# A change to a kernel

A Trainium2 kernel in raw Bass. Each change is traced through the code before it is run; then its result is given, and at the end why.

## The inputs

From the reference program:

~~~python
kernel_name = 'mk_seq_postln_d1_jaxref_r4_8f460c'
~~~

The reference program's inputs, by name, type and shape:

~~~text
L0_attn_x: float32 [1, 4096, 256]
L0_attn_Wd_q_w: float32 [256, 128]
L0_attn_Wd_q_b: float32 [128]
L0_attn_Wu_q_w: float32 [128, 256]
L0_attn_Wu_q_b: float32 [256]
L0_attn_Wq_r_w: float32 [128, 256]
L0_attn_Wq_r_b: float32 [256]
L0_attn_Wk_r_w: float32 [256, 256]
L0_attn_Wk_r_b: float32 [256]
L0_attn_Wd_kv_w: float32 [256, 128]
L0_attn_Wd_kv_b: float32 [128]
L0_attn_Wu_k_w: float32 [128, 256]
L0_attn_Wu_k_b: float32 [256]
L0_attn_Wu_v_w: float32 [128, 256]
L0_attn_Wu_v_b: float32 [256]
L0_attn_Wo_w: float32 [256, 256]
L0_attn_Wo_b: float32 [256]
L0_ffn_weight_int8: int8 [256, 256]
L0_ffn_weight_scale: float32 [256, 1]
L0_ffn_bias: float32 [256]
~~~

## The kernel

This version passes the check below. Parts that the changes do not touch are left out, as marked.

~~~python
import numpy as np
import concourse.bass as bass
from concourse import mybir
from contextlib import ExitStack
S = 4096
D = 256
DQ = 128
H = 16
HD = D // H
EPS = 1e-5
SCALE = 1.0 / float(np.sqrt(np.float32(H + DQ + DQ)))
CH = 512
NCH = S // CH
HALF = S // 2
TH = HALF // 128
NT = 2 * H
PAIRS = NT // 2
KT = S // 128
QB = HALF // CH
BATCHES1 = ((TH, 22), (22, 28), (28, KT))
BATCHES2 = ((0, 12), (12, 22), (22, KT))
UPPER = KT // 2
BY_VECTOR = (15, 30, 31)
FIRST_BY_VECTOR = (15,)
SLOTS, SLOT = 3, 2
BANKS = (6, 7)
RING = 24
def by_vector(t):
    return BY_VECTOR if t else FIRST_BY_VECTOR
def head_blocks(t):
    low, high = ([kt for kt in half if kt not in by_vector(t)] for half in (range(UPPER), range(UPPER, KT)))
    both = min(len(low), len(high))
    blocks = [b for n in range(both) for j in range(QB) for b in ((low[n], j), (high[n], j))]
    return blocks + [(kt, j) for kt in low[both:] + high[both:] for j in range(QB)]
HEAD_BLOCKS = [head_blocks(t) for t in range(NT)]
GROUPS = [(t, blocks[n:n + SLOT]) for t, blocks in enumerate(HEAD_BLOCKS) for n in range(0, len(blocks), SLOT)]
STEPS_ALL = len(GROUPS)
HEAD_STEP = [next(g for g, (of, _) in enumerate(GROUPS) if of == t) for t in range(NT)] + [STEPS_ALL]
TILES = [(t, kt) for t in range(NT) for kt in by_vector(t)]
CYCLES = len(TILES)
PLACE = {(t, kt, j): (g * SLOT + k) % RING for g, (t, blocks) in enumerate(GROUPS) for k, (kt, j) in enumerate(blocks)}
LAG = 4
VALUE_PHASES = (0, 1, 2)
BLOCK_PHASES = (2, 1)
FIRST_BLOCKS = 14
BEFORE = 3
BEHIND = 4
VECTOR_LATE = 4
URGENT = 4
def value_steps(t):
    length = HEAD_STEP[t + 1] - HEAD_STEP[t]
    steps = []
    for k in range(KT):
        s = HEAD_STEP[t] + LAG + k * length // KT
        s = max(s, steps[-1] + 1 if steps else 0)
        while s % SLOTS not in VALUE_PHASES:
            s += 1
        steps.append(min(s, STEPS_ALL))
    return steps
VALUE_STEPS = [value_steps(t) for t in range(NT)]
TURN = [steps[0] for steps in VALUE_STEPS] + [STEPS_ALL]
def make_block_steps():
    steps = []
    for t in range(NT):
        first = TURN[t] + BEHIND if t else 0
        last = TURN[t + 1] - BEFORE if t + 1 < NT else STEPS_ALL - 20
        n = FIRST_BLOCKS if t == 0 else len(BY_VECTOR) * QB
        n = min(n, QB * CYCLES - len(steps))
        for k in range(n):
            s = first + (last - first) * k // (n - 1)
            s += s % SLOTS not in BLOCK_PHASES and k < n - 1
            steps.append(s)
    return steps
BLOCK_STEP = make_block_steps()
assert BLOCK_STEP == sorted(BLOCK_STEP) and len(BLOCK_STEP) == QB * CYCLES
COPY_AFTER = {FIRST_BLOCKS - 1 + len(BY_VECTOR) * QB * t: t for t in range(NT - 1)}
COPY_BLOCK = {t: n for n, t in COPY_AFTER.items()}
def value_bank(t):
    return BANKS[(t + 1) % 2]
def block_bank(n):
    return BANKS[sum(n > of for of in COPY_AFTER) % 2]
# ... lines 82 to 98 left out
VALUES = make_values()
VALUE_ORDER = [v for at in VALUES for v in at]
assert [t for t, _ in VALUE_ORDER] == [t for t in range(NT) for _ in range(KT)]
VALUE_COUNT = {v: n + 1 for n, v in enumerate(VALUE_ORDER)}
def ring_need(g):
    before = g - RING // SLOT
    return max(VALUE_COUNT[GROUPS[before][0], kt] for kt, _ in GROUPS[before][1]) if before >= 0 else 0
HK = 3 * HD
PROJECT_CYCLE = next(c for c in range(CYCLES) if BLOCK_STEP[QB * c + QB - 1] >= HEAD_STEP[TH + 1])
PROJECT_STEP = {min(BLOCK_STEP[QB * (PROJECT_CYCLE + n) + QB - 1] + 3, BLOCK_STEP[QB * (PROJECT_CYCLE + n + 1)] - 1): n for n in range(TH)}
STATS_BLOCK = QB * (PROJECT_CYCLE + TH)
NORM_BLOCK = STATS_BLOCK + TH + 12
def project_bank(n):
    return block_bank(QB * (PROJECT_CYCLE + n) + QB - 1)
OT = value_bank(0)
HALF_CH = NCH // 2
DKV, DQ_, KR_, UK_, KHI, QR_, UQ_, QHI = range(8)
K_GROUPS, Q_GROUPS = (DKV, KR_, UK_, KHI), (DQ_, QR_, UQ_, QHI)
def make_products():
    order = [("p", c, e) for c in range(HALF_CH) for e in range(8)]
    late = range(HALF_CH, NCH)
    order.append(("p", HALF_CH, DKV))
    for c in late:
        order += [("p", c, KR_)] + [("p", c + 1, DKV)] * (c + 1 < NCH) + [("p", c, DQ_), ("p", c, UK_), ("p", c, KHI)]
    for c in late:
        order += [("p", c, QR_), ("p", c, UQ_), ("p", c, QHI)]
    return order + [("v", 0, n) for n in range(KT // 2)]
PRODUCTS = make_products()
DONE = {p: n + 1 for n, p in enumerate(PRODUCTS)}
EARLY_PRODUCTS = 8 * HALF_CH
LATE_BANKS = 5
PRODUCT_BANK = {p: n % 8 if n < EARLY_PRODUCTS else (n - EARLY_PRODUCTS) % LATE_BANKS for n, p in enumerate(PRODUCTS)}
BANK_BEFORE = {p: max((q for q in PRODUCTS[:n] if PRODUCT_BANK[q] == PRODUCT_BANK[p]), key=DONE.get, default=None)
               for n, p in enumerate(PRODUCTS)}
Q_LENGTH_BANKS, K_LENGTH_BANK, SMALL_BANK = (5, 6), 6, 7
PARTS = [(c, n) for c in range(HALF_CH) for n in "kq"] + [(c, "k") for c in range(HALF_CH, NCH)] \
    + [(c, "q") for c in range(HALF_CH, NCH)]
ROTATED = {p: 3 * (n + 1) for n, p in enumerate(PARTS)}
TABLES = list(range(NCH)) + list(range(HALF_CH, NCH))
def tables_of(c, n):
    return c if n == "k" or c < HALF_CH else c + HALF_CH
def make_slots():
    slots, passed = {}, {}
    for c, n in PARTS:
        slot = ("k" if c >= NCH - 2 else n), c % 2
        before = passed.setdefault(slot, [])
        slots[c, n] = slot, len(before), (before[-1] if before else None)
        before.append((c, n))
    return slots
SLOT_OF = make_slots()
SLOT_PARTS = {slot: sum(of == slot for of, _, _ in SLOT_OF.values()) for slot, _, _ in SLOT_OF.values()}
def make_vector_steps():
    steps = []
    for c in range(HALF_CH):
        steps += [(name, c, n) for name in ("add", "high") for n in "kq"]
        steps += [("square", c, n) for n in "kq"] + [("low", c, n) for n in "kq"]
    for n in "kq":
        steps += [(name, c, n) for c in range(HALF_CH, NCH) for name in ("add", "high", "square", "low")]
    return steps
STEP = {p: n + 1 for n, p in enumerate(make_vector_steps())}
assert len(PROJECT_STEP) == TH and NORM_BLOCK + TH + 8 < QB * CYCLES
KR = 6 * HD
KM = KR + 3
K_SCALE = 2.0 ** 6
Q_SCALE = float(np.float32(SCALE / np.log(2.0) * 2.0 ** 8))
UNIT = 2.0 ** 14
EXP_SCALE = float(np.float32(np.log(2.0) / UNIT))
SHIFT_K = -(2.0 ** 7)
LOWEST = -126.0 * UNIT
TO_BITS = 2.0 ** 23 / UNIT
LEAD = 0.013534166053898067
POLY = [float(np.float32(c / LEAD)) for c in
        (0.50996422, 0.31201605, 0.16661336, -0.0021252)]
V_SCALE = float(np.float32(LEAD / 2))
THETA = (np.float32(10000.0) ** (np.float32(-2.0) * np.arange(D // 2, dtype=np.float32))
         / np.float32(D // 2)).astype(np.float32)
TURNED = 32
assert not THETA[TURNED // 2:].any()
FRACTION = 0.55
SUM_LOW = 2.0 ** -88
SUM_HIGH = 2.0 ** 90
SHIFT_MOST = 126.0 / (1.0 - FRACTION) * FRACTION * UNIT / -SHIFT_K
SQUARE_MOST = 6.0e4 ** 2
MAGIC = 1.5 * 2.0 ** 23
W_DQ, W_DKV, W_KR, W_UK, W_QR, W_UQ, W_UV, W_O, W_END = np.cumsum(
    [0, 2 * DQ, 2 * DQ, 2 * D, D, D, D, D, 2 * D]).tolist()
B_DQ, B_DKV, B_KR, B_UK, B_QR, B_UQ, B_UV, B_END = 0, 1, 2, 4, 6, 8, 10, 12
def build(nc, xT_d, x_d, w_d, bias_d, rows_d, tab_d, sel_d, ident_d, w8_d, out_d,
# ... lines 187 to 191 left out
    ALU = mybir.AluOpType
    ACT = mybir.ActivationFunctionType
    AX = mybir.AxisListType.X
    ds = bass.ds
    ctx = ExitStack()
    with ctx:
        def sb(name, shape, dt):
            return ctx.enter_context(nc.sbuf_tensor(name, shape, dt))
        def sem(name):
            return ctx.enter_context(nc.semaphore(name))
        def dram(name, shape, dt):
            return nc.dram_tensor(name, shape, dt).ap()
# ... lines 204 to 263 left out
        arena = sb("arena", [128, 30 * 1024], fp32)
        def cut(at, shape, dt=fp32):
            n = int(np.prod(shape)) // (2 if dt in (bf16, fp16) else 1)
            a = arena[:, at:at + n]
            if dt != fp32:
                a = a.bitcast(dt)
            if len(shape) == 2:
                a = a.rearrange("p (a b) -> p a b", b=shape[1])
            return a
        K1 = 1024
        C = {n: [cut((2 * m + p) * K1, (2, CH)) for p in range(2)] for m, n in enumerate("kq")}
        A = {n: [cut(4 * K1 + (2 * m + p) * CH, (CH,)) for p in range(2)] for m, n in enumerate("kq")}
        B = {n: [cut(6 * K1 + (2 * m + p) * CH, (CH,))[0:TURNED, :] for p in range(2)] for m, n in enumerate("kq")}
# ... lines 277 to 281 left out
        V = arena[:, 22 * K1:30 * K1].rearrange("p (h t r) -> p h t r", h=H, r=HD)
        RING_A, RING_B = 24, 5
        def ring(at, n=1):
            if at < RING_A:
                return arena[:, at * CH:(at + n) * CH]
            return pool_a[:, (RING_B + at - RING_A) * CH:(RING_B + at - RING_A + n) * CH]
# ... lines 288 to 292 left out
        Y = cut(22 * K1, (KT, D))
# ... lines 294 to 296 left out
        Z = [ctkv[:, :].rearrange("p (t n) -> p t n", n=D), cut(4 * K1, (TH, D))]
# ... lines 298 to 308 left out
        AGAIN = [(half, cc, n) for half in range(2) for cc in range(HALF_CH) for n in "kq"]
        thirds = [cut(7 * K1 + n * CH, (2, CH), bf16) for n in range(3)]
        def heads_out(half, k, at, n, rows=slice(0, 128)):
            if half == 0:
                return ctkv[rows, k * HALF + at:k * HALF + at + n]
            return (pool_a[:, 5 * CH:5 * CH + HALF], bits)[k][rows, at:at + n]
        PS = ctx.enter_context(nc.psum_tensor("PS", [128, 8 * CH], fp32))
        def bank(b, n=1):
            return PS[:, b * CH:(b + n) * CH]
# ... lines 318 to 324 left out
        s_swap = {n: [sem(f"{n}_swapped{p}") for p in range(2)] for n in "kq"}
        s_rope = sem("rope_products")
        s_dve = sem("vector_step")
        s_parts = {n: [sem(f"{n}_parts_out{p}") for p in range(2)] for n in "kq"}
# ... lines 329 to 338 left out
        s_m = sem("shifts_out")
# ... lines 340 to 406 left out
        fast, full = Attention("a_"), Attention("f_")
# ... lines 408 to 416 left out
        NSTEP = 7
        def load_stack(sp, s, t, par):
            h = t % H
            for half in range(2):
                low = 64 * half
                for at, first, n in ((0, 0, 2), (2, 0, 1)):
                    sp.dma_start(Kst[par][low + HD * at:low + HD * (at + n), :],
                                 k_rows[first:first + n, ds(h, 1), :, half * HALF:(half + 1) * HALF]
                                 .rearrange("a h r c -> (a h) r c")).then_inc(s, 16)
                for at, first, n in ((0, 0, 1), (1, 0, 2)):
                    sp.dma_start(Qst[par][low + HD * at:low + HD * (at + n), :],
                                 q_rows[first:first + n, ds(t, 1), :, :]
                                 .rearrange("a h r c -> (a h) r c")).then_inc(s, 16)
        def load_shift(sp, s, t, par):
            for half in range(2):
                sp.dma_start(Qst[par][64 * half + HK:64 * half + HK + 1, :], m_rows[ds(t, 1), :]).then_inc(s, 16)
        STACK_INC = 10 * 16
        NOT_FIRST = [kt for kt in BY_VECTOR if kt not in FIRST_BY_VECTOR]
        assert NOT_FIRST == list(range(KT - len(NOT_FIRST), KT))
        ONES_ALL = 3 + len(by_vector(0)) + len(by_vector(1)) + 1
        def load_values(sp, s, t, par):
            sp.dma_start(Vh[par][:, :, 0:HD],
                         v_dram[ds(t % H, 1), :, :].rearrange("a p (t r) -> (a p) t r", r=HD)).then_inc(s, 16)
        def load_thirds(sp, s, t):
            h = t % H
            def head_rows(src, at, first, n, copies):
                part = src[first:first + n, ds(at, 1), :, :].rearrange("a h r c -> (a h) r c")
                return part if n == copies else part.broadcast_to([copies, HD, part.shape[2]])
            first = 0
            for n in (3, 2, 1):
                sp.dma_start(K3[HD * first:HD * (first + n), :], head_rows(k3_rows, h, 0, n, n)).then_inc(s, 16)
                sp.dma_start(Q3[HD * first:HD * (first + n), :], head_rows(q3_rows, t, 3 - n, 1, n)).then_inc(s, 16)
                first += n
        def store_head(sp, a, t, count, par):
            sp.wait_ge(a.norm, NORM0 + NSTEP * count + 5)
            for j in range(QB):
                sp.dma_start(o_rows[ds(t, 1), :, j * CH:(j + 1) * CH].rearrange("a r c -> (a r) c"),
                             o_norm[par][32 * j:32 * j + HD, :]).then_inc(a.out[par], 16)
        def attention_sync(sp, a, first, end):
            for t in range(first, end):
                par = t % 2
                sp.wait_ge(a.qk, QK0 + HEAD_STEP[t + 1])
                load_stack(sp, a.stack[par], t + 2, par)
                load_shift(sp, a.stack[par], t + 2, par)
                store_head(sp, a, t, t, par)
                load_values(sp, a.vh[par], t + 2, par)
        def load_heads(sp, a, half, parts, until):
            for par in range(2):
                sp.wait_ge(a.out[par], 1 + 16 * QB * until // 2)
            for k, rows in parts:
                sp.dma_start(heads_out(half, k, 0, HALF, rows),
                             o_dram[half, k * 128 + rows.start:k * 128 + rows.stop, :]).then_inc(a.heads[half], 16)
        EVERY, MOST = slice(0, 128), slice(0, 128 - 2 * HD)
        def last_heads(sp, a):
            for par in range(2):
                first = 128 - (2 - par) * HD
                sp.wait_ge(a.norm, NORM0 + NSTEP * (NT - 2 + par) + 5)
                for j in range(QB):
                    sp.dma_start(heads_out(1, 1, j * CH, CH, slice(first, first + HD)),
                                 o_norm[par][32 * j:32 * j + HD, :]).then_inc(a.last, 16)
        def attention_tensor(pe, a, behind_first):
            def score_block(out, par, kt, j):
                low = 64 * (kt // UPPER)
                at = kt % UPPER * 128
                return nc.tensor.matmul(out, Kst[par][low:low + HK + 1, at:at + 128],
                                        Qst[par][low:low + HK + 1, j * CH:(j + 1) * CH], start=True, stop=True)
            def scores(g):
                t, blocks = GROUPS[g]
                if g == HEAD_STEP[t]:
                    pe.wait_ge(a.stack[t % 2], STACK_INC * (t // 2 + 1))
                for k, (kt, j) in enumerate(blocks):
                    last = score_block(bank(g % SLOTS * SLOT + k), t % 2, kt, j)
                last.then_inc(a.qk, 1)
# ... lines 490 to 525 left out
            def project_first(n):
                if n == 0:
                    pe.wait_ge(a.heads[0], 16 * 2)
                    pe.wait_ge(a.yb, KT)
                pe.wait_ge(b_bits, QB * (PROJECT_CYCLE + n + 1))
                project_tile(n, bank(project_bank(n))[:, 0:D]).then_inc(p_proj, 1)
# ... lines 532 to 547 left out
        def bias_out():
            for k in range(2):
                last = nc.tensor.matmul(PS[:, OT * CH:OT * CH + D], bv_wide[:, k, :],
                                        w[:, W_O + k * D:W_O + (k + 1) * D], start=k == 0, stop=k == 1)
            last.then_inc(s_bo, 1)
        def project_tile(t, out, cs=(0, 1), starts=True, stops=True):
            for c in cs:
                last = nc.tensor.matmul(out, heads_out(t // TH, c, t % TH * 128, 128),
                                        w[:, W_O + c * D:W_O + (c + 1) * D], start=c == 0 and starts, stop=c == 1 and stops)
            return last
        PROJECT = (5, 6, 7)
        def project_half(pe, a, half):
            pe.wait_ge(a.heads[half], 16 * 2)
            for g in range(TH // 2):
                n = TH // 2 * half + g
                if g >= len(PROJECT):
                    pe.wait_ge(a.added, n - len(PROJECT) + 1)
                for k in range(2):
                    at = PROJECT[g % len(PROJECT)] * CH + k * D
                    last = project_tile(2 * n + k, PS[:, at:at + D])
                last.then_inc(a.proj, 1)
            pe.wait_ge(a.added, TH // 2 * (half + 1))
        def serial_attention_tensor(pe, a):
            with pe.Fori(0, NT) as t:
                pe.wait_ge(a.stack[0], 7 * 16 * (t + 1))
                pe.wait_ge(a.vh[0], 16 * (t + 1))
                for kt in range(KT):
# ... lines 575 to 587 left out
        def serial_attention_scalar(act, a):
            with act.Fori(0, NT) as t:
                for kt in range(KT):
                    act.wait_ge(a.qk, QK0 + KT * t + kt + 1)
                    act.wait_ge(a.pv, PV0 + KT * t + kt)
                    nc.scalar.activation(P3, bank(0, QB), ACT.Exp, scale=EXP_SCALE,
                                         bias=small[:, 8 + (kt in BY_VECTOR):9 + (kt in BY_VECTOR)]).then_inc(a.exp, 1)
        def serial_attention_vector(dve, a):
            with dve.Fori(0, NT // 2) as i:
                for par in range(2):
                    norm(dve, a, 2 * i + par, i, par)
        def serial_attention_sync(sp, a):
            def one(t, par):
                sp.wait_ge(a.qk, QK0 + KT * t)
                load_thirds(sp, a.stack[0], t)
                sp.dma_start(Q3[KR:KM, :],
                             m3_rows[:, ds(t, 1), :].rearrange("a b c -> a (b c)")).then_inc(a.stack[0], 16)
                sp.wait_ge(a.pv, PV0 + KT * t)
                load_values(sp, a.vh[0], t, 0)
                store_head(sp, a, t, t, par)
# ... lines 608 to 616 left out
        def add_tiles(dve, a, n, b):
            y2 = Y[:, 2 * n:2 * n + 2, :]
            dve.wait_ge(a.proj, n + 1)
            nc.vector.tensor_tensor(y2, bank(b).rearrange("p (a b) -> p a b", a=2), y2, ALU.add).then_inc(a.added, 1)
        def add_half(dve, a, half):
            for g in range(TH // 2):
                add_tiles(dve, a, TH // 2 * half + g, PROJECT[g % len(PROJECT)])
        def tile_stats(s, n):
            for t in (2 * n, 2 * n + 1):
                nc.vector.bn_stats(bn[:, t, :], Y[:, t, :]).then_inc(s, 1)
        def tile_moments(s, n):
            for t in (2 * n, 2 * n + 1):
                nc.vector.bn_aggr(mv[:, t, :], bn[:, t, :]).then_inc(s, 1)
        def stats(dve, a, tiles):
            for t in tiles:
                nc.vector.bn_stats(bn[:, t, :], Y[:, t, :]).then_inc(a.bn, 1)
            dve.wait_ge(a.bn, tiles[-1] + 1)
            for t in tiles:
                nc.vector.bn_aggr(mv[:, t, :], bn[:, t, :]).then_inc(a.mv, 1)
        def deviation(s, first, end):
            nc.scalar.activation(rstd[:, first:end], mv[:, first:end, 1], ACT.Sqrt, bias=small[:, 6:7]).then_inc(s, 1)
        def inverse(dve, s, count, first, end):
            nc.vector.reciprocal(rstd[:, first:end], rstd[:, first:end]).then_inc(s, 1)
            dve.wait_ge(s, count + 1)
            nc.vector.scalar_tensor_tensor(out=nmr[:, first:end], in0=mv[:, first:end, 0], scalar=-1.0,
                                           in1=rstd[:, first:end], op0=ALU.mult, op1=ALU.mult).then_inc(s, 1)
        def norm_by_vector(s, tiles):
            for t in tiles:
                nc.vector.tensor_scalar(Y[:, t, :], Y[:, t, :], rstd[:, t:t + 1], nmr[:, t:t + 1],
                                        ALU.mult, ALU.add).then_inc(s, 1)
        def norm_by_scalar(s, tiles):
            for t in tiles:
                nc.scalar.activation(Y[:, t, :], Y[:, t, :], ACT.Identity, bias=nmr[:, t:t + 1],
                                     scale=rstd[:, t:t + 1]).then_inc(s, 1)
        def largest(s, q):
            nc.vector.tensor_reduce(absmax[:, q:q + 1], Y[:, 8 * q:8 * q + 8, :].rearrange("p t n -> p (t n)"),
                                    AX, ALU.max, apply_absolute_value=True).then_inc(s, 1)
        def add_out_bias(s):
            for t in range(KT):
                nc.gpsimd.tensor_tensor(Y[:, t, :], Y[:, t, :], bo, ALU.add).then_inc(s, 1)
        def add_ffn_bias(s, half, first=0, end=TH):
            for t in range(first, end):
                nc.gpsimd.tensor_tensor(Z[half][:, t, :], Y[:, TH * half + t, :], fb, ALU.add).then_inc(s, 1)
        def scale_and_round(engine, part, s):
            engine.tensor_scalar(qf[:, part * 1024:(part + 1) * 1024],
                                 Y[:, 4 * part:4 * part + 4, :].rearrange("p t n -> p (t n)"), xs[:, 1:2], MAGIC,
                                 ALU.mult, ALU.add).then_inc(s, 1)
        def attention_scalar(act, a):
            waited = 0
            for g, (t, blocks) in enumerate(GROUPS):
# ... lines 667 to 671 left out
                if at == RING_A and g < RING:
                    act.wait_ge(s_m, 16 * 2 * HALF_CH)
                    act.wait_ge(a.stack[1], STACK_INC)
                nc.scalar.activation(ring(at, k), bank(g % SLOTS * SLOT, k),
                                     ACT.Exp, scale=EXP_SCALE).then_inc(a.exp, 1)
        def norm(dve, a, count, i, par):
            norm_copy(dve, a, count, OT)
            norm_rest(dve, a, count, i, par)
        def norm_copy(dve, a, count, b):
            dve.wait_ge(a.pv, PV0 + KT * count + KT)
            nc.vector.tensor_copy(o_raw, bank(b)).then_inc(a.norm, 1)
# ... lines 683 to 701 left out
        def block_bits(dve, n, j):
            dve.wait_ge(b_qk, n + 1)
            nc.vector.tensor_scalar(bits[:, j * CH:(j + 1) * CH].bitcast(int32), bank(block_bank(n)), LOWEST, TO_BITS,
                                    ALU.max, ALU.mult).then_inc(b_bits, 1)
        def split_bits(dve, n):
            dve.wait_ge(b_bits, QB * (n + 1))
            if n:
                dve.wait_ge(b_exp, n)
            nc.vector.tensor_scalar(mantissa.bitcast(int32), bits.bitcast(int32), 0x007FFFFF, 0x3F800000,
                                    ALU.bitwise_and, ALU.bitwise_or).then_inc(b_split, 1)
            nc.vector.tensor_scalar(power.bitcast(int32), bits.bitcast(int32), 0x7F800000, 0x40000000,
                                    ALU.bitwise_and, ALU.bitwise_xor).then_inc(b_split, 1)
        def poly_step(dve, a, c, j):
            t = poly[c % 2]
            if j == 0:
# ... lines 717 to 719 left out
                nc.vector.scalar_tensor_tensor(out=t, in0=mantissa, scalar=POLY[3], in1=mantissa,
                                               op0=ALU.add, op1=ALU.mult).then_inc(b_poly, 1)
            else:
                dve.wait_ge(b_poly, 3 * c + j)
                last = nc.vector.scalar_tensor_tensor(out=t, in0=t, scalar=POLY[3 - j],
                                                      in1=power if j == 3 else mantissa,
                                                      op0=ALU.add, op1=ALU.mult)
                last.then_inc(b_exp if j == 3 else b_poly, 1)
        def attention_vector(dve, a, hooks):
            for c in range(CYCLES):
# ... lines 730 to 749 left out
        def add_first(dve, n):
            dve.wait_ge(p_proj, n + 1)
            nc.vector.tensor_tensor(Y[:, n, :], bank(project_bank(n))[:, 0:D], Y[:, n, :], ALU.add).then_inc(p_added, 1)
        def load_x(eng, c):
            eng.dma_start(xT[c % 2], xT_d[:, ds(c * CH, CH)].rearrange("(k p) c -> p k c", k=2)).then_inc(s_x[c % 2], 16)
        block_ = ctx.enter_context(nc.Block())
        @block_.sync
        def _(sp):
            def load_tables(c, par):
                sp.dma_start(tab[par], tab_d[:, :, ds(c * CH, CH)]).then_inc(s_tab[par], 16)
# ... lines 760 to 773 left out
            def chunk_of(dst):
                return dst.rearrange("(k p) c -> p k c", k=2)
            def store_parts(c, n):
                (m, p), _, _ = SLOT_OF[c, n]
                sp.wait_ge(s_dve, STEP["low", c, n])
                half, at = divmod(c, HALF_CH)
                for part in range(2):
                    dst = k_dram[part, :, c * CH:(c + 1) * CH] if n == "k" else q_dram[part, half, :, at * CH:(at + 1) * CH]
                    sp.dma_start(chunk_of(dst), parts[m][p][:, part, :, :]).then_inc(s_parts[m][p], 16)
            def next_tables(load, last_part):
                if load + 2 < len(TABLES):
                    sp.wait_ge(s_rope, ROTATED[last_part])
                    load_tables(TABLES[load + 2], load % 2)
            def store_shift(half):
                sp.wait_ge(s_shift, half + 1)
                for c in range(HALF_CH):
                    sp.dma_start(m_dram[half, :, c * CH:(c + 1) * CH], shift[32 * c:32 * c + H, half, :]).then_inc(s_m, 16)
            for c in range(HALF_CH):
                next_tables(c, (c, "q"))
                for n in "kq":
                    store_parts(c, n)
            for c in range(HALF_CH, NCH):
                next_tables(c, (c, "k"))
                store_parts(c, "k")
            for par in range(2):
                sp.wait_ge(s_parts["k"][par], 32 * HALF_CH)
                sp.wait_ge(s_parts["q"][par], 32 * (HALF_CH // 2))
            load_stack(sp, fast.stack[0], 0, 0)
            for c in range(HALF_CH, NCH):
                next_tables(c + HALF_CH, (c, "q"))
                store_parts(c, "q")
                if c == HALF_CH:
                    store_shift(0)
                if c == HALF_CH + 1:
                    sp.wait_ge(s_m, 16 * HALF_CH)
                    load_shift(sp, fast.stack[0], 0, 0)
            load_stack(sp, fast.stack[1], 1, 1)
            load_shift(sp, fast.stack[1], 1, 1)
            store_shift(1)
            sp.wait_ge(s_ev, len(PRODUCTS))
            sp.dma_start(v_dram.rearrange("h p n -> p h n"), V.rearrange("p h t r -> p h (t r)")).then_inc(s_vout, 16)
            sp.wait_ge(s_m, 16 * 2 * HALF_CH)
            for par in range(2):
                for n in "kq":
                    sp.wait_ge(s_parts[n][par], 32 * SLOT_PARTS[n, par])
            sp.wait_ge(s_vout, 16)
            sp.wait_ge(s_v0, 3)
            sp.dma_start(Y, x_d.rearrange("(t p) n -> p t n", p=128)).then_inc(fast.y, 16)
# ... lines 822 to 832 left out
            with sp.If(bad == 1):
                sp.wait_ge(fast.added, KT // 2)
                sp.dma_start(again_w, w_d[:, 0:W_UV]).then_inc(t_w, 16)
                for at, (half, cc, n) in enumerate(AGAIN):
# ... lines 837 to 845 left out
                    for part in range(3):
# ... lines 847 to 850 left out
                        sp.dma_start(chunk_of(dst), thirds[part]).then_inc(t_out, 16)
                sp.wait_ge(t_out, 1 + 48 * 2 * NCH)
                with sp.Fori(0, NT) as t:
                    sp.wait_ge(g_out, 1 + 16 * t)
# ... lines 855 to 866 left out
            def store(ready, count, first, end):
                sp.wait_ge(ready, count)
                sp.dma_start(out_d[first * 128:end * 128, :].rearrange("(t p) n -> p t n", p=128),
                             Y[:, first:end, :]).then_inc(e_out, 16)
# ... lines 871 to 878 left out
        def _(pe):
            pe.wait_ge(s_w, 48)
            def wcut(at, k=0, width=0, lo=0):
                return w[:, at + k * width + lo:at + k * width + lo + 128]
            def product(p):
# ... lines 884 to 907 left out
                if e in (DKV, DQ_):
                    pe.wait_ge(s_x[c % 2], 16 * (c // 2 + 1))
                if e in (UK_, KHI):
                    pe.wait_ge(s_w2, 16)
                    pe.wait_ge(s_ev, DONE["p", c, DKV])
                if e in (QR_, UQ_, QHI):
                    pe.wait_ge(s_sum, 1)
                    pe.wait_ge(s_ev, DONE["p", c, DQ_])
                for k, (l, r) in enumerate(zip(lhsT, rhs)):
                    last = nc.tensor.matmul(bank(b), l, r, start=k == 0, stop=k == len(lhsT) - 1)
                last.then_inc(s_mm, 1)
            def lengths(n, half, b):
                pe.wait_ge(s_dve, STEP["square", HALF_CH * half + HALF_CH - 1, n])
                for k in range(2):
                    for c in range(HALF_CH):
                        at = half * HALF + c * CH
                        last = nc.tensor.matmul(PS[32 * c:32 * c + 32, b * CH:(b + 1) * CH], sel[:, k, :],
                                                sq[n][:, k, at:at + CH], start=k == 0, stop=k == 1)
                last.then_inc(s_len, 1)
            def in_bank(b):
                return max(n for p, n in DONE.items() if n <= EARLY_PRODUCTS and PRODUCT_BANK[p] == b)
            for p in PRODUCTS:
                if p == ("p", HALF_CH + 2, UK_):
                    pe.wait_ge(s_const, 1)
                    pe.wait_ge(s_ev, in_bank(K_LENGTH_BANK))
                    lengths("k", 0, K_LENGTH_BANK)
                if p == ("p", HALF_CH + 3, UK_):
                    pe.wait_ge(s_ev, in_bank(Q_LENGTH_BANKS[0]))
                    lengths("q", 0, Q_LENGTH_BANKS[0])
                if p == ("p", HALF_CH + 3, QHI):
                    pe.wait_ge(s_kmax, 1)
                    lengths("k", 1, K_LENGTH_BANK)
                if p == ("v", 0, 1):
                    pe.wait_ge(s_ev, in_bank(SMALL_BANK))
                    pe.wait_ge(s_kmax, 3)
                    nc.tensor.transpose(PS[0:1, SMALL_BANK * CH:SMALL_BANK * CH + 128], kmax[:, 2:3], ident[:, :]).then_inc(s_kt, 1)
                if p == ("v", 0, 4):
                    pe.wait_ge(s_kmax, 5)
                    nc.tensor.matmul(PS[:, SMALL_BANK * CH + 128:SMALL_BANK * CH + 129], kmax_row[0:1, 32:160], ones[0:1, 0:1],
                                     start=True, stop=True).then_inc(s_kt, 1)
                product(p)
            pe.wait_ge(s_shift, 1)
            pe.wait_ge(s_range, 1)
            pe.wait_ge(s_ev, len(PRODUCTS))
            pe.wait_ge(s_rows_in, 64)
            attention_tensor(pe, fast, lambda: lengths("q", 1, Q_LENGTH_BANKS[1]))
            pe.wait_ge(fast.exp, STEPS_ALL)
            pe.wait_ge(fast.heads[1], 16)
            pe.wait_ge(b_bits, QB * CYCLES)
# ... lines 957 to 980 left out
                    def again(b, products):
                        for k, (lhs, moving) in enumerate(products):
                            last = nc.tensor.matmul(bank(b), again_w[:, lhs:lhs + 128], moving, start=k == 0, stop=k == len(products) - 1)
                        return last
# ... lines 985 to 1017 left out
            def transposes(n):
                pe.wait_ge(e_qi, n + 1)
                if n >= 4:
                    pe.wait_ge(e_qt, n - 3)
                tb = bank(n % 4).bitcast(bf16)
                for c in range(2):
                    for t in range(4):
                        at = (c * 4 + t) * 128
                        last = nc.tensor.transpose(tb[:, at:at + 128], qi[:, 4 * n + t, c * 128:(c + 1) * 128],
                                                   identb[:, :])
                last.then_inc(e_tr, 1)
# ... lines 1029 to 1047 left out
        def _(act):
# ... lines 1049 to 1054 left out
            def evacuate(p):
                kind, c, e = p
                b = PRODUCT_BANK[p]
                if kind == "v":
                    act.wait_ge(s_mm, DONE[p])
                    for k in range(2):
                        kt = 2 * e + k
                        last = nc.scalar.activation(
                            V[:, :, kt, :], PS[:, b * CH + k * D:b * CH + (k + 1) * D].rearrange("p (h r) -> p h r", r=HD),
                            ACT.Copy, scale=V_SCALE if kt in BY_VECTOR else 1.0)
                    last.then_inc(s_ev, 1)
                    return
                n = "q" if e in Q_GROUPS else "k"
                (m, par), _, before = SLOT_OF[c, n]
                whole, turned_part = C[m][par], A[m][par]
                dst = {DKV: ctkv[:, c * CH:(c + 1) * CH], DQ_: ctq[c % 4], KR_: turned_part, QR_: turned_part,
                       UK_: whole[:, 0, :], UQ_: whole[:, 0, :], KHI: whole[:, 1, :], QHI: whole[:, 1, :]}[e]
                at = {DKV: bias[:, B_DKV:B_DKV + 1], DQ_: bias[:, B_DQ:B_DQ + 1], KR_: bias[:, B_KR:B_KR + 1],
                      UK_: bias[:, B_UK:B_UK + 1], KHI: bias1[:, 0:1], QR_: bias[:, B_QR:B_QR + 1],
                      UQ_: bias[:, B_UQ:B_UQ + 1], QHI: bias1[:, 1:2]}[e]
                if before:
                    if e in (KR_, QR_):
                        act.wait_ge(s_dve, STEP["add", *before])
                    if e in (UK_, UQ_):
                        act.wait_ge(s_dve, STEP["low", *before])
                if e == DQ_ and c >= 4:
                    act.wait_ge(s_mm, DONE["p", c - 4, QHI])
                act.wait_ge(s_mm, DONE[p])
                nc.scalar.activation(dst, bank(b), ACT.Identity, bias=at,
                                     scale=1.0 if e in (DKV, DQ_) else K_SCALE if n == "k" else Q_SCALE).then_inc(s_ev, 1)
                if e in (KR_, QR_):
                    act.wait_ge(s_ev, DONE[p])
                    if before:
                        act.wait_ge(s_rope, ROTATED[before])
                    for o in range(2):
                        act.dma_start(B[m][par][1 - o:TURNED:2, :], A[m][par][o:TURNED:2, :]).then_inc(s_swap[m][par], 16)
            def shifts(half):
                act.wait_ge(s_len, (2, 4)[half])
                act.wait_ge(s_kmax, 6)
                nc.scalar.activation(shift[:, half, :], bank(Q_LENGTH_BANKS[half]), ACT.Sqrt,
                                     scale=kmax[:, 3:4]).then_inc(s_shift, 1)
            for p in PRODUCTS:
                evacuate(p)
                if p[0] == "p" and p[2] == KHI and p[1] + 2 < NCH:
                    load_x(act, p[1] + 2)
                if p == ("v", 0, 5):
                    shifts(0)
            shifts(1)
            act.wait_ge(s_dve, len(STEP))
            nc.scalar.activation(xs[:, 0:1], small[:, 6:7], ACT.Exp)
            attention_scalar(act, fast)
            nc.scalar.activation(xs[:, 0:1], small[:, 6:7], ACT.Sqrt)
            for b, (first, end) in enumerate(BATCHES1):
                act.wait_ge(fast.mv, end)
                deviation(fast.sd, first, end)
                if b != 1:
                    n = min(b, 1)
                    act.wait_ge(fast.rs, 2 * n + 2)
# ... lines 1113 to 1148 left out
        def _(pool):
# ... lines 1150 to 1159 left out
            for c, n in PARTS:
# ... lines 1161 to 1167 left out
                pool.wait_ge(s_rope, ROTATED[c, n] - 1)
                nc.gpsimd.tensor_tensor(a, a, b, ALU.add).then_inc(s_rope, 1)
            pool.wait_ge(s_ev, len(PRODUCTS))
            few_kt = KT - len(NOT_FIRST)
# ... lines 1172 to 1180 left out
            pool.wait_ge(fast.mv, TH)
            nc.gpsimd.tensor_scalar(nmr[:, 0:TH], mv[:, 0:TH, 1], EPS, None, ALU.add).then_inc(p_rs, 1)
            pool.wait_ge(p_rs, 1)
            nc.gpsimd.tensor_tensor(rstd[:, 0:TH], nmr[:, 0:TH], minus_half[:, 0:TH], ALU.pow).then_inc(p_rs, 1)
# ... lines 1185 to 1205 left out
        def _(dve):
# ... lines 1207 to 1220 left out
            nc.vector.tensor_tensor(w[:, W_UQ + 128:W_UQ + D], w[:, W_UQ + 128:W_UQ + D], w[:, W_QR + 128:W_QR + D],
                                    ALU.add).then_inc(s_sum, 1)
            dve.wait_ge(s_w, 48)
            nc.vector.tensor_scalar(bias[:, B_KR:B_QR], bias[:, B_KR:B_QR], K_SCALE, None, ALU.mult).then_inc(s_scaled, 1)
            nc.vector.tensor_scalar(bias[:, B_QR:B_UV], bias[:, B_QR:B_UV], Q_SCALE, None, ALU.mult).then_inc(s_scaled, 1)
            dve.wait_ge(s_scaled, 2)
            for n, (b, c) in enumerate(((B_KR, B_UK), (B_QR, B_UQ))):
                nc.vector.tensor_tensor(bias1[:, n:n + 1], bias[:, b + 1:b + 2], bias[:, c + 1:c + 2],
                                        ALU.add).then_inc(s_bias, 1)
            nc.vector.memset(ones[:, :], 1.0).then_inc(s_scaled, 1)
            nc.vector.memset(zero_row[:, :], 0.0)
# ... lines 1232 to 1241 left out
            def vector_step(name, c, n):
                (m, par), passed, _ = SLOT_OF[c, n]
                x, hi, lo = C[m][par], parts[m][par][:, 0, :, :], parts[m][par][:, 1, :, :]
                if name == "add":
                    dve.wait_ge(s_ev, DONE["p", c, KHI if n == "k" else QHI])
                    dve.wait_ge(s_rope, ROTATED[c, n])
                    nc.vector.tensor_tensor(x[:, 0, :], x[:, 0, :], A[m][par], ALU.add).then_inc(s_dve, 1)
                elif name == "high":
                    if passed:
                        dve.wait_ge(s_parts[m][par], 32 * passed)
                    dve.wait_ge(s_dve, STEP["add", c, n])
                    nc.vector.tensor_copy(hi, x).then_inc(s_dve, 1)
                elif name == "square":
                    dve.wait_ge(s_dve, STEP["high", c, n])
                    nc.vector.tensor_tensor(sq[n][:, :, c * CH:(c + 1) * CH], hi, hi, ALU.mult).then_inc(s_dve, 1)
                else:
                    dve.wait_ge(s_dve, STEP["high", c, n])
                    nc.vector.tensor_tensor(lo, x, hi, ALU.subtract).then_inc(s_dve, 1)
            def key_lengths(half):
                dve.wait_ge(s_len, (1, 3)[half])
                nc.vector.reduce_max(kmax[:, half:half + 1], bank(K_LENGTH_BANK), AX).then_inc(s_kmax, 1)
                if half:
                    dve.wait_ge(s_kmax, 2)
                    nc.vector.tensor_tensor(kmax[:, 2:3], kmax[:, 0:1], kmax[:, 1:2], ALU.max).then_inc(s_kmax, 1)
            def key_row():
                dve.wait_ge(s_kt, 1)
                nc.vector.reduce_max(kmax_row[:, 0:32], PS[0:1, SMALL_BANK * CH:SMALL_BANK * CH + 128]
                                     .rearrange("p (c r) -> p r c", r=32), AX).then_inc(s_kmax, 1)
                dve.wait_ge(s_kmax, 4)
                nc.vector.tensor_scalar(kmax_row[:, 32:160].rearrange("p (c r) -> p c r", r=32),
                                        kmax_row[:, 0:32].unsqueeze(1).to_broadcast([1, HALF_CH, 32]),
                                        FRACTION ** 2 / SHIFT_K ** 2, None, ALU.mult).then_inc(s_kmax, 1)
            def key_column():
                dve.wait_ge(s_kt, 2)
                nc.vector.tensor_copy(kmax[:, 3:4], PS[:, SMALL_BANK * CH + 128:SMALL_BANK * CH + 129]).then_inc(s_kmax, 1)
            def query_lengths(half):
                dve.wait_ge(s_len, (2, 4)[half])
                dve.wait_ge(s_shift, half + 1)
                nc.vector.reduce_max(kmax[:, 4 + half:5 + half], bank(Q_LENGTH_BANKS[half]), AX).then_inc(s_range, 1)
            for name, c, n in STEP:
                vector_step(name, c, n)
                if (name, n) == ("low", "k") and c == HALF_CH + 2:
                    key_lengths(0)
                if (name, n) == ("low", "k") and c == NCH - 1:
                    key_lengths(1)
                if (name, n) == ("add", "q") and c == HALF_CH:
                    key_row()
                if (name, n) == ("high", "q") and c == HALF_CH:
                    key_column()
            query_lengths(0)
            query_lengths(1)
            nc.vector.memset(sums_ok[:, :], 1.0).then_inc(s_sums, 1)
            dve.wait_ge(s_bo, 1)
            nc.vector.tensor_tensor(bo, PS[:, OT * CH:OT * CH + D], bo, ALU.add).then_inc(s_bo2, 1)
            def check_range():
                dve.wait_ge(s_range, 2)
                for n in range(3):
                    nc.vector.tensor_scalar(range_ok[:, n:n + 1], kmax[:, (2, 4, 5)[n]:(2, 4, 5)[n] + 1],
                                            SQUARE_MOST, None, ALU.is_le).then_inc(s_range, 1)
                dve.wait_ge(s_range, 5)
                nc.vector.tensor_tensor(kmax[:, 4:5], kmax[:, 4:5], kmax[:, 5:6], ALU.max).then_inc(s_range, 1)
                dve.wait_ge(s_range, 6)
                nc.vector.tensor_tensor(kmax[:, 4:5], kmax[:, 4:5], kmax[:, 3:4], ALU.mult).then_inc(s_range, 1)
# ... lines 1305 to 1312 left out
            def ffn_weights():
                nc.vector.tensor_tensor(wscaled, w8[:, :, :], fs2, ALU.mult).then_inc(s_wp, 1)
                for n in range(3):
                    dve.wait_ge(s_wp, 2 * n + 1)
                    nc.vector.tensor_copy(wparts[n], wscaled).then_inc(s_wp, 1)
                    if n < 2:
                        dve.wait_ge(s_wp, 2 * n + 2)
                        nc.vector.tensor_tensor(wscaled, wscaled, wparts[n], ALU.subtract).then_inc(s_wp, 1)
            def first_stats(n):
                if n < TH:
                    nc.vector.bn_stats(bn[:, n, :], Y[:, n, :]).then_inc(fast.bn, 1)
                if n:
                    dve.wait_ge(fast.bn, n)
                    nc.vector.bn_aggr(mv[:, n - 1, :], bn[:, n - 1, :]).then_inc(fast.mv, 1)
            def first_norms(n):
                if n == 0:
                    dve.wait_ge(p_rs, 4)
                norm_by_vector(fast.z, (n,))
            def first_largest(q):
                dve.wait_ge(fast.z, 8 * q + 8)
                largest(fast.am, q)
# ... lines 1334 to 1339 left out
            dve.wait_ge(s_bad, 1)
            nc.vector.tensor_scalar(small[:, 1:2], small[:, 0:1], -1.0, 1.0, ALU.mult, ALU.add).then_inc(s_bad, 1)
            for g in range(TH // 2 + 2):
                n = TH // 2 + g
# ... lines 1344 to 1363 left out
            with dve.If(bad == 1):
                for at, (half, cc, n) in enumerate(AGAIN):
                    latent, turn_b, up_b, high = (B_DKV, B_KR, B_UK, 0) if n == "k" else (B_DQ, B_QR, B_UQ, 1)
                    scale = K_SCALE if n == "k" else Q_SCALE
                    dve.wait_ge(t_mm, 4 * at + 1)
                    nc.vector.tensor_scalar(again_c, bank(0), bias[:, latent:latent + 1], None, ALU.add).then_inc(t_ev, 1)
                    dve.wait_ge(t_mm, 4 * at + 2)
                    nc.vector.tensor_scalar(again_a, bank(1), scale, bias[:, turn_b:turn_b + 1], ALU.mult, ALU.add).then_inc(t_ev, 1)
                    dve.wait_ge(t_mm, 4 * at + 4)
                    nc.vector.tensor_scalar(whole[:, 0, :], bank(2), scale, bias[:, up_b:up_b + 1], ALU.mult, ALU.add).then_inc(t_ev, 1)
                    nc.vector.tensor_scalar(whole[:, 1, :], bank(3), scale, bias1[:, high:high + 1], ALU.mult, ALU.add).then_inc(t_ev, 1)
                    dve.wait_ge(t_swap, 32 * (at + 1))
                    dve.wait_ge(t_ev, 8 * at + 4)
                    nc.vector.tensor_tensor(again_b, again_b, again_tab[:, 1, :], ALU.mult).then_inc(t_ev, 1)
                    nc.vector.tensor_tensor(again_a[0:TURNED, :], again_a[0:TURNED, :], again_tab[:, 0, :], ALU.mult).then_inc(t_ev, 1)
                    dve.wait_ge(t_ev, 8 * at + 6)
                    nc.vector.tensor_tensor(again_a[0:TURNED, :], again_a[0:TURNED, :], again_b, ALU.add).then_inc(t_ev, 1)
                    dve.wait_ge(t_ev, 8 * at + 7)
                    nc.vector.tensor_tensor(whole[:, 0, :], whole[:, 0, :], again_a, ALU.add).then_inc(t_ev, 1)
                    dve.wait_ge(t_ev, 8 * at + 8)
                    dve.wait_ge(t_out, 1 + 48 * at)
# ... lines 1385 to 1422 left out
            def largest_of_four(n, first):
                nc.vector.tensor_reduce(absmax[:, 2 + n:3 + n], Y[:, first:first + 4, :].rearrange("p t n -> p (t n)"),
                                        AX, ALU.max, apply_absolute_value=True).then_inc(e_am, 1)
            dve.wait_ge(fast.am, 2)
            dve.wait_ge(e_fin, 4)
# ... lines 1428 to 1439 left out
            nc.vector.tensor_scalar(small[0:1, 4:5], small[0:1, 3:4], 1.0 / 127.0, EPS,
                                    ALU.mult, ALU.max).then_inc(e_sc, 1)
            dve.wait_ge(e_sc, 2)
            nc.vector.reciprocal(small[0:1, 5:6], small[0:1, 4:5]).then_inc(e_sc, 1)
# ... lines 1444 to 1448 left out
            for g in range(KT // 2 + 2):
                if g < KT // 2:
# ... lines 1451 to 1454 left out
                    nc.vector.scalar_tensor_tensor(out=Y[:, first:first + 2, :],
                                                   in0=bank(4 + g % 4).rearrange("p (a b) -> p a b", a=2),
                                                   scalar=xs[:, 0:1], in1=Z[first // TH][:, first % TH:first % TH + 2, :],
                                                   op0=ALU.mult, op1=ALU.add).then_inc(e_y2, 1)
                if 1 <= g <= KT // 2:
                    dve.wait_ge(e_y2, g)
# ... lines 1461 to 1472 left out
_A = "L0_attn_"
_F = "L0_ffn_"
def kernel(**inputs):
    import concourse.bacc as bacc
    from concourse.bass_utils import run_bass_kernel_spmd
    def get(name):
        return np.asarray(inputs[name])
    def fold(m):
        return m.reshape(-1, 128, m.shape[1]).transpose(1, 0, 2).reshape(128, -1)
    def columns(b):
        return b.reshape(-1, 128).T
    x = get(_A + "x").reshape(S, D)
    angle = (np.arange(S, dtype=np.float32)[None, :] * np.repeat(THETA[:TURNED // 2], 2)[:, None]).astype(np.float32)
    sign = np.tile(np.float32([-1, 1]), TURNED // 2)[:, None]
# ... lines 1487 to 1506 left out
    for name, a in arrays.items():
        given[name + "_dram"] = a = np.ascontiguousarray(a)
        args.append(nc.dram_tensor(name + "_dram", a.shape, mybir.dt.from_np(a.dtype), kind="ExternalInput").ap())
    args.append(nc.dram_tensor("out", (S, D), mybir.dt.float32, kind="ExternalOutput").ap())
# ... lines 1511 to 1514 left out
~~~

## The check

Each version is built for the chip and then run in the instruction-level simulator with its race detector on. The run must end, and the outputs must be finite and agree with the reference within bounds. A version can fail by a data race, a semaphore race, a deadlock, NaN or inf, wrong values, a read of memory that it has not written, or a refusal by the build. The simulator fills memory that was never written with NaN and refuses most reads of bytes that still belong to an earlier tile.

## Change 1, to the kernel above

~~~diff
--- before.py
+++ after.py
@@ -113,14 +113,13 @@
 OT = value_bank(0)
 HALF_CH = NCH // 2
 DKV, DQ_, KR_, UK_, KHI, QR_, UQ_, QHI = range(8)
+LATE = (HALF_CH + 2, HALF_CH + 3, HALF_CH, HALF_CH + 1)
 K_GROUPS, Q_GROUPS = (DKV, KR_, UK_, KHI), (DQ_, QR_, UQ_, QHI)
 def make_products():
     order = [("p", c, e) for c in range(HALF_CH) for e in range(8)]
-    late = range(HALF_CH, NCH)
-    order.append(("p", HALF_CH, DKV))
-    for c in late:
-        order += [("p", c, KR_)] + [("p", c + 1, DKV)] * (c + 1 < NCH) + [("p", c, DQ_), ("p", c, UK_), ("p", c, KHI)]
-    for c in late:
+    for c in range(HALF_CH, NCH):
+        order += [("p", c, e) for e in (DKV, KR_, DQ_, UK_, KHI)]
+    for c in LATE:
         order += [("p", c, QR_), ("p", c, UQ_), ("p", c, QHI)]
     return order + [("v", 0, n) for n in range(KT // 2)]
 PRODUCTS = make_products()
@@ -132,15 +131,15 @@
                for n, p in enumerate(PRODUCTS)}
 Q_LENGTH_BANKS, K_LENGTH_BANK, SMALL_BANK = (5, 6), 6, 7
 PARTS = [(c, n) for c in range(HALF_CH) for n in "kq"] + [(c, "k") for c in range(HALF_CH, NCH)] \
-    + [(c, "q") for c in range(HALF_CH, NCH)]
+    + [(c, "q") for c in LATE]
 ROTATED = {p: 3 * (n + 1) for n, p in enumerate(PARTS)}
-TABLES = list(range(NCH)) + list(range(HALF_CH, NCH))
+TABLES = list(range(NCH)) + list(LATE[2:])
 def tables_of(c, n):
-    return c if n == "k" or c < HALF_CH else c + HALF_CH
+    return c if n == "k" or c not in LATE[2:] else c + HALF_CH
 def make_slots():
     slots, passed = {}, {}
     for c, n in PARTS:
-        slot = ("k" if c >= NCH - 2 else n), c % 2
+        slot = ("k" if c in LATE[2:] else n), c % 2
         before = passed.setdefault(slot, [])
         slots[c, n] = slot, len(before), (before[-1] if before else None)
         before.append((c, n))
@@ -152,8 +151,8 @@
     for c in range(HALF_CH):
         steps += [(name, c, n) for name in ("add", "high") for n in "kq"]
         steps += [("square", c, n) for n in "kq"] + [("low", c, n) for n in "kq"]
-    for n in "kq":
-        steps += [(name, c, n) for c in range(HALF_CH, NCH) for name in ("add", "high", "square", "low")]
+    for c, n in PARTS[2 * HALF_CH:]:
+        steps += [(name, c, n) for name in ("add", "high", "square", "low")]
     return steps
 STEP = {p: n + 1 for n, p in enumerate(make_vector_steps())}
 assert len(PROJECT_STEP) == TH and NORM_BLOCK + TH + 8 < QB * CYCLES
@@ -793,20 +792,21 @@
                 for n in "kq":
                     store_parts(c, n)
             for c in range(HALF_CH, NCH):
-                next_tables(c, (c, "k"))
+                if c < NCH - 2:
+                    next_tables(c, (c, "k"))
                 store_parts(c, "k")
             for par in range(2):
                 sp.wait_ge(s_parts["k"][par], 32 * HALF_CH)
                 sp.wait_ge(s_parts["q"][par], 32 * (HALF_CH // 2))
+            next_tables(NCH - 2, (NCH - 2, "q"))
             load_stack(sp, fast.stack[0], 0, 0)
-            for c in range(HALF_CH, NCH):
-                next_tables(c + HALF_CH, (c, "q"))
+            next_tables(NCH - 1, (NCH - 1, "q"))
+            store_shift(0)
+            store_parts(LATE[0], "q")
+            sp.wait_ge(s_m, 16 * HALF_CH)
+            load_shift(sp, fast.stack[0], 0, 0)
+            for c in LATE[1:]:
                 store_parts(c, "q")
-                if c == HALF_CH:
-                    store_shift(0)
-                if c == HALF_CH + 1:
-                    sp.wait_ge(s_m, 16 * HALF_CH)
-                    load_shift(sp, fast.stack[0], 0, 0)
             load_stack(sp, fast.stack[1], 1, 1)
             load_shift(sp, fast.stack[1], 1, 1)
             store_shift(1)
@@ -917,7 +917,7 @@
                     last = nc.tensor.matmul(bank(b), l, r, start=k == 0, stop=k == len(lhsT) - 1)
                 last.then_inc(s_mm, 1)
             def lengths(n, half, b):
-                pe.wait_ge(s_dve, STEP["square", HALF_CH * half + HALF_CH - 1, n])
+                pe.wait_ge(s_dve, max(STEP["square", HALF_CH * half + c, n] for c in range(HALF_CH)))
                 for k in range(2):
                     for c in range(HALF_CH):
                         at = half * HALF + c * CH
@@ -934,14 +934,14 @@
                 if p == ("p", HALF_CH + 3, UK_):
                     pe.wait_ge(s_ev, in_bank(Q_LENGTH_BANKS[0]))
                     lengths("q", 0, Q_LENGTH_BANKS[0])
-                if p == ("p", HALF_CH + 3, QHI):
+                if p == ("p", LATE[1], QHI):
                     pe.wait_ge(s_kmax, 1)
                     lengths("k", 1, K_LENGTH_BANK)
-                if p == ("v", 0, 1):
+                if p == ("p", LATE[2], UQ_):
                     pe.wait_ge(s_ev, in_bank(SMALL_BANK))
                     pe.wait_ge(s_kmax, 3)
                     nc.tensor.transpose(PS[0:1, SMALL_BANK * CH:SMALL_BANK * CH + 128], kmax[:, 2:3], ident[:, :]).then_inc(s_kt, 1)
-                if p == ("v", 0, 4):
+                if p == ("p", LATE[3], QR_):
                     pe.wait_ge(s_kmax, 5)
                     nc.tensor.matmul(PS[:, SMALL_BANK * CH + 128:SMALL_BANK * CH + 129], kmax_row[0:1, 32:160], ones[0:1, 0:1],
                                      start=True, stop=True).then_inc(s_kt, 1)
@@ -1097,7 +1097,7 @@
                 evacuate(p)
                 if p[0] == "p" and p[2] == KHI and p[1] + 2 < NCH:
                     load_x(act, p[1] + 2)
-                if p == ("v", 0, 5):
+                if p == ("p", LATE[2], QHI):
                     shifts(0)
             shifts(1)
             act.wait_ge(s_dve, len(STEP))
@@ -1284,11 +1284,10 @@
                     key_lengths(0)
                 if (name, n) == ("low", "k") and c == NCH - 1:
                     key_lengths(1)
-                if (name, n) == ("add", "q") and c == HALF_CH:
                     key_row()
-                if (name, n) == ("high", "q") and c == HALF_CH:
                     key_column()
-            query_lengths(0)
+                if (name, n) == ("low", "q") and c == LATE[0]:
+                    query_lengths(0)
             query_lengths(1)
             nc.vector.memset(sums_ok[:, :], 1.0).then_inc(s_sums, 1)
             dve.wait_ge(s_bo, 1)
~~~

### Trace

**Step 1. The hunks in order.**
- `LATE = (6, 7, 4, 5)` is new. `make_products` emits late chunks as DKV, KR, DQ, UK, KHI, then the late query products in LATE order. This touches DONE, PRODUCT_BANK and BANK_BEFORE.
- PARTS puts the late q parts in LATE order. TABLES shrinks to 10 entries. `tables_of` and `make_slots` give 4 and 5 the special role. `make_vector_steps` follows PARTS.
- Sync: table loads, `load_stack`, `store_shift(0)` and the q stores are reordered.
- `lengths` waits for the largest square step of its half.
- PE hooks for `lengths("k", 1)`, the transpose (bank 7) and the small matmul (bank 7) move earlier.
- Act: `shifts(0)` moves to after (4, QHI).
- Vector: `key_row` and `key_column` follow `key_lengths(1)`; `query_lengths(0)` follows low (6, q).

Left out in part: product, attention_tensor, make_values, the Pool multiplications, the first table loads and others.

**Step 2. Product numbers and banks.** Early products are 1 to 32. Late chunk c=4 is 33 to 37, c=7 is 48 to 52. Banks repeat as DKV 0, KR 1, DQ 2, UK 3, KHI 4. Then QR6, UQ6, QHI6 = 53, 54, 55 in banks 0, 1, 2; chunk 7 = 56, 57, 58 in 3, 4, 0; chunk 4 = 59, 60, 61 in 1, 2, 3; chunk 5 = 62, 63, 64 in 4, 0, 1; v = 65 to 80. No late product uses 5, 6 or 7, so the length and small banks stay free.

**Step 3. Do x and the latents survive long enough?** `load_x(act, p[1] + 2)` follows the evacuation of KHI c, whose `act.wait_ge(s_mm, DONE[p])` covers all of DKV, KR, DQ, UK and KHI of c. DKV c waits `s_x[c % 2]` at `16 * (c // 2 + 1)`. UK and KHI wait for DKV's evacuation. `ctq[c % 4]` holds 4 to 7 at once, each guarded by `DONE["p", c - 4, QHI]`; the q products read them in any order. Closed.

**Step 4. Slots.** Slot (k,0): (0,k), (2,k), (4,k), (6,k), (4,q). Slot (k,1): (1,k), (3,k), (5,k), (7,k), (5,q). Slot (q,0): (0,q), (2,q), (6,q). Slot (q,1): (1,q), (3,q), (7,q). Counts are 5 and 3. QR6's predecessor is (2,q); QR4's is (6,k), so its evacuation waits for add (6,k), UQ4 for low (6,k), and the swap into B for ROTATED of (6,k). `high` (4,q) has passed = 4 and waits 128 on `s_parts["k"][0]`, which the four k stores supply. Every reuse has its wait.

**Step 5. Tables.** TABLES = 0..7, 4, 5. `tables_of(4,"q")` = 8 gives TABLES[8] = 4, and (5,q) = 9 gives 5; (6,q) and (7,q) give 6 and 7, still resident. Sync: c=4 loads 6 into tab[0] after (4,k); c=5 loads 7 into tab[1] after (5,k); c=6, 7 load nothing. `next_tables(6, (6,"q"))` loads load 8 into tab[0] after the last reader (6,q); 7+2 = 9 < 10 likewise. Could load 6 overwrite what (4,q) needs? No, (4,q) reads load 8. The Pool's own table waits are left out, but its order is PARTS and the parities agree.

**Step 6. Does Vector, now blocked after low (7,k), close a cycle?** `key_lengths(1)` waits s_len 3, from PE before product 58. PE gets there needing s_kmax 1 and square (7,k), both earlier on Vector. `key_row` waits s_kt 1: the transpose before UQ4 (60) needs s_kmax 3, already given. `key_column` waits s_kt 2: the matmul before QR5 (62) needs s_kmax 5, from `key_row`. On the way PE needs evacuations for products 58 to 61: bank holders 53, 54, 55 and 56. Act's evacuations of those wait on (2,q) and (3,q) steps, long done. No Vector step after low (7,k) is needed. Closed.

**Step 7. Does Act at `shifts(0)` close one?** It stands after evacuation 61 and waits s_len 2 and s_kmax 6. `key_column` gives 6 once PE issues the matmul before QR5. That matmul precedes QR5's own bank wait (57), so Act's stop at 61 holds nothing needed. QR4's evacuation needs only (6,k) work.

**Step 8. `query_lengths(0)` on Vector after low (6,q).** It waits s_shift 1. Act reaches `shifts(0)` with add and low (6,k), ROTATED (6,k) and s_kmax 6, all before. Low (6,q) itself needs s_ev 55, table 6, its swap and 64 on `s_parts["q"][0]`. No edge goes back. PE's later `s_range` 1 follows.

**Step 9. Sync order.** Before `load_stack(0)` it waits for ROTATED (6,q): swap from evacuation 53, table 6, no q store. Then ROTATED (7,q): evacuation 56, table 7. Then s_shift 1 by step 7, then low (6,q) by step 8. Does anything upstream want table 8 first? Only (4,q), and its load is already issued. `load_stack(0)` reads q_dram half 0, chunks 0 to 3, whose completion is covered by s_parts 128 and 64; (6,q) writes half 1. `s_m` reaches 64 from exactly four stores, as `store_shift(1)` is later, so `load_shift` reads landed data. stack[0] still gets 8 + 2 DMAs, 160 = STACK_INC.

**Step 10. PSUM sharing.** Bank 7: `key_row`'s read ends before s_kmax 4, and the next matmul there waits 5; `key_column` waits s_kt 2. Bank 6: `lengths("k",1)` waits s_kmax 1, after the first read; PE later passes s_kmax 3 and 5, after the second read, before `lengths("q",1)`. Bank 5: Act reads, then Vector behind s_shift. Both reads precede PE's attention through s_shift 1 and s_range 1. The Trainium skill's PSUM page makes two engines on one bank and quadrant an error even read against read; the s_shift wait separates these two.

**Step 11. Square steps.** Half 1 of q now ends with square (5,q), and the max in `lengths` takes it. For half 0 and for k the max is c=3 and c=7. `high` (5,q) needs only k stores. `shifts(1)` waits s_len 4 from the callback; its place in attention_tensor is left out and unaltered. Is `ident` loaded by the earlier transpose? Its load is not printed; `s_w`, `s_const` and others precede both positions, so only a wait inside product v0 could matter.

**Step 12. Weighing.** No cycle, stale buffer or miscounted semaphore was found. The riskiest change is Vector blocked in `key_column` while Act blocks in `shifts(0)`; it closes because the matmul after `pe.wait_ge(s_kmax, 5)` precedes `product(p)` for QR5. The remainder is the unprinted table and ident waits. Forecast: it passes.

Verdict before the run: it passes the check (chance of passing: 86 in 100).

### Result

The version passed the check. It also gave the right result on a Trainium2 chip.

## Why change 1 passed

A near version failed with a data race:

~~~text
RaceCondition: Single-core race (core 0)
READ(arena) without proper synchronization with prior op WRITE(arena) which is DVE instruction #81, but this READ is only synchronized with DVE instructions through #77.
Prior Instruction I-19038 : DVE TensorTensor wait:S[vector_step]>=58 out=[dt.bfloat16@arena_set+36864:[[61440, 128], [4096, 2], [1, 512]]] in=[dt.float16@parts_or_sums_set:[[12288, 128], [1, 1024]], dt.float16@parts_or_sums_set:[[12288, 128], [1, 1024]]] op=AluOpType.mult  update:S[vector_step]++1
[cut]
~~~

From that version to this one:

~~~diff
--- before.py
+++ after.py
@@ -918,5 +918,5 @@
                 last.then_inc(s_mm, 1)
             def lengths(n, half, b):
-                pe.wait_ge(s_dve, STEP["square", HALF_CH * half + HALF_CH - 1, n])
+                pe.wait_ge(s_dve, max(STEP["square", HALF_CH * half + c, n] for c in range(HALF_CH)))
                 for k in range(2):
                     for c in range(HALF_CH):
~~~

The likeliest break is `lengths("q", 1, ...)`. With q parts in LATE order 6, 7, 4, 5, the late q steps are 49 to 64: square (6,q) is 51, (7,q) 55, (4,q) 59 and (5,q) 63. The old expression, `STEP["square", HALF_CH * half + HALF_CH - 1, n]`, names chunk 7 and so waits for 55, while the matmuls read `sq[n]` of all four chunks. The new `max(STEP["square", HALF_CH * half + c, n] for c in range(HALF_CH))` waits for 63.

The near version kept the old line. Its message names a DVE multiply that waits for `S[vector_step]>=58`: high (4,q) is step 58, so this is square (4,q), step 59, DVE instruction #81. The read is synchronized only through #77, four instructions earlier, which fits step 55. The message does not name the reader; it is likely the PE matmul in `lengths`. Square (5,q) lay equally outside that wait, but the message does not name it.

In the kernel before the change, chunk 7 was the last q part, so the old wait covered all four. The deciding rule comes from the code: a counting wait covers only steps up to its value, and the reordering made chunk 7 second. The new blocking waits also close, because the matmul that `key_column` needs is issued before `product(p)` for QR5.

The trace in hindsight. Step 11 decided it: it asked which square ends half 1 and answered square (5,q), covered by the `max`; recounted, that is 63 against 55 for chunk 7. The product numbers, banks, slot counts, table loads and the counts 64, 128 and 160 recompute as written.

Step 12 ranked the Vector and Act blocking as the riskiest change; the near version's run shows that the square wait is a concrete break too. The pass settles, in the simulator, the doubts about the unprinted Pool table waits, the `ident` load and the callback's place in `attention_tensor`. Step 11's remark on a wait inside product v0 and step 5's "the parities agree" rested on left-out lines.

To carry over. When a change reorders the parts that a counting semaphore numbers, recompute every wait that names one part as the last of a group, and check that its value covers all parts the reader touches.
